# A change to a kernel

A Trainium2 kernel in raw Bass. Each change is traced through the code before it is run; then its result is given, and at the end why.

## The inputs

From the reference program:

~~~python
kernel_name = 'mk_adj_resnorm_d4_adj_r2_343e44'
~~~

The reference program's inputs, by name, type and shape:

~~~text
x: float32 [32, 256, 384]
adj: bool [32, 256, 256]
L0_gnn_W: float32 [12, 384, 32]
L0_gnn_b: float32 [32]
L0_gnn_w_src: float32 [12, 32, 1]
L0_gnn_w_dst: float32 [12, 32, 1]
L0_gnn_H_w: float32 [384, 384]
L0_gnn_H_b: float32 [384]
L1_gnn_Wq: float32 [384, 384]
L1_gnn_bq: float32 [384]
L1_gnn_Wk: float32 [384, 384]
L1_gnn_bk: float32 [384]
L1_gnn_Wv: float32 [384, 384]
L1_gnn_bv: float32 [384]
L1_gnn_Wf: float32 [384, 384]
L1_gnn_bf: float32 [384]
L2_gnn_W: float32 [12, 384, 32]
L2_gnn_b: float32 [32]
L2_gnn_w_src: float32 [12, 32, 1]
L2_gnn_w_dst: float32 [12, 32, 1]
L2_gnn_H_w: float32 [384, 384]
L2_gnn_H_b: float32 [384]
L3_gnn_W: float32 [12, 384, 32]
L3_gnn_b: float32 [32]
L3_gnn_w_src: float32 [12, 32, 1]
L3_gnn_w_dst: float32 [12, 32, 1]
L3_gnn_H_w: float32 [384, 384]
L3_gnn_H_b: float32 [384]
~~~

## The kernel

This version passes the check below. Parts that the changes do not touch are left out, as marked.

~~~python
import concourse.bass as bass
from concourse import mybir
from contextlib import ExitStack
P = 128
WSCALE = 64.0
EPS = 1e-5
NEG = 9.0e15
class Graph:
    def __init__(self, pairs, layer, half, parity):
        self.pairs, self.layer, self.half, self.p = pairs, layer, half, parity
        self.s = half * 2 + parity
    def moved(self, halves, parity):
# ... lines 13 to 15 left out
        elif isinstance(half, int) and half == self.pairs:
# ... lines 17 to 22 left out
    def before(self):
        return self.moved(-1, self.p)
# ... lines 25 to 31 left out
    def __init__(self, sem, graphs, layers, per=1):
        self.sem, self.graphs, self.layers, self.per = sem, graphs, layers, per
    def at(self, graph, k=None):
        base = sum(self.per * self.graphs for layer in self.layers if layer < graph.layer)
        if graph.layer not in self.layers:
            return base
        value = graph.s * self.per + (base + (self.per if k is None else k))
        return max(value, 0) if isinstance(value, int) else value
# ... lines 40 to 44 left out
    def at(self, graph):
        if graph.layer < 0:
            return 0
        return graph.half * 16 + (graph.layer * 16 * (self.graphs // 2) + 16)
def residual_graph_layers(nc, a, out):
# ... lines 50 to 60 left out
    LAYERS, ATT = 4, 1
    GATS = tuple(layer for layer in range(LAYERS) if layer != ATT)
# ... lines 63 to 69 left out
    with ctx:
# ... lines 71 to 100 left out
        eps_whole = sb("eps_whole", [P, NT])
        eps_half = sb("eps_half", [P, NT])
# ... lines 103 to 125 left out
        buf_c = sb("buf_c", [P, 2 * NT * C])
# ... lines 127 to 195 left out
        def normalise_factors(graph, eps):
            nc.gpsimd.wait_ge(mv_ready.sem, mv_ready.at(graph))
            nc.gpsimd.tensor_tensor(var_eps[:, :], mean_var[:, :, 1], eps, ALU.add).then_inc(veps_ready.sem, 1)
            nc.gpsimd.wait_ge(veps_ready.sem, veps_ready.at(graph))
            nc.gpsimd.tensor_tensor(rstd[:, :], var_eps[:, :], minus_half[:, :], ALU.pow)\
                .then_inc(rstd_ready.sem, 1)
            nc.gpsimd.wait_ge(rstd_ready.sem, rstd_ready.at(graph))
            nc.gpsimd.tensor_tensor(mean_rstd[:, :], mean_var[:, :, 0], rstd[:, :], ALU.mult)\
                .then_inc(mr_ready.sem, 1)
            nc.gpsimd.wait_ge(mr_ready.sem, mr_ready.at(graph))
            nc.gpsimd.tensor_tensor(shift[:, :], mean_rstd[:, :], minus_one[:, :], ALU.mult)\
                .then_inc(shift_ready.sem, 1)
        def normalise_apply(graph):
            nc.scalar.wait_ge(shift_ready.sem, shift_ready.at(graph))
            nc.scalar.wait_ge(saved.of(graph), saved.at(graph.before()))
            for t in range(NT):
                nc.scalar.activation(x_out[:, graph.p, t, :], y[:, t, :], ACT.Identity, bias=shift[:, t:t + 1],
                                     scale=rstd[:, t:t + 1]).then_inc(normed.sem, 1)
# ... lines 214 to 258 left out
        gate_ps_ready = Signal(sem("gate_ps_ready"), B, GATS, NT)
        gate_t_ready = Signal(sem("gate_t_ready"), B, GATS)
# ... lines 261 to 269 left out
        delta_ready = Signal(sem("delta_ready"), B, GATS)
        gated_ready = Signal(sem("gated_ready"), B, GATS)
# ... lines 272 to 377 left out
        def load_x(sp, g):
# ... lines 379 to 381 left out
            sp.wait_ge(xt_ready.sem, xt_ready.at(g.before()))
            src = x_dram[g.s] if g.layer == 0 else x_all[:, g.s]
            sp.dma_start(x_in[:, g.p], src).then_inc(x_loaded.of(g), 16)
        def load_res(sp, g):
            sp.wait_ge(y_ready.sem, y_ready.at(g.before()))
# ... lines 387 to 395 left out
        END = graph(LAYERS - 1, B // 2 - 1, 1)
        def exists(g):
            return 0 <= g.layer < LAYERS
        def is_gat(g):
            return g.layer in GATS
        def is_att(g):
            return g.layer == ATT
# ... lines 403 to 414 left out
        with nc.Block() as block:
# ... lines 416 to 431 left out
            def _(pool):
# ... lines 433 to 436 left out
                nc.gpsimd.memset(eps_whole[:, :], EPS)
                nc.gpsimd.memset(eps_half[:, :], EPS / 4)
# ... lines 439 to 453 left out
        with nc.Block() as block:
            @block.sync
            def _(sp):
                def step(g):
                    ahead = g.next().next()
                    if exists(ahead):
                        load_x(sp, ahead)
                    load_res(sp, g)
                    if exists(g.prev()):
# ... lines 463 to 473 left out
                store(sp, END)
                sp.wait_ge(saved.of(END.prev()), saved.at(END.prev()))
                sp.wait_ge(saved.of(END), saved.at(END))
            @block.tensor
            def _(pe):
# ... lines 479 to 550 left out
                def gat_step(g):
                    n, ahead = g.next(), g.next().next()
                    for j in range(PAIRS):
                        if exists(n):
                            if j < NT:
                                values(n, j)
                            elif j == 2:
                                transpose_th(n)
                            elif j == 3:
                                scores(n)
                            elif j == 5:
# ... lines 562 to 564 left out
                                if exists(ahead):
# ... lines 566 to 570 left out
                        if exists(n):
# ... lines 572 to 574 left out
                            elif j == 5:
# ... lines 576 to 633 left out
                def att_step(g):
                    n, b, ahead = g.next(), g.prev(), g.next().next()
                    for h in range(MH):
# ... lines 637 to 641 left out
                        if h == 1 and is_att(b):
# ... lines 643 to 654 left out
                        if h in (4, 5) and is_att(b):
# ... lines 656 to 676 left out
                def gat_to_att(g):
                    n, ahead = g.next(), g.next().next()
                    for j in range(PAIRS):
# ... lines 680 to 685 left out
                        elif j == 2:
# ... lines 687 to 689 left out
                        elif j == 4:
                            project_k(n, range(KC))
                        elif j == 5:
# ... lines 693 to 699 left out
                def att_to_gat(g):
                    n, b, ahead = g.next(), g.prev(), g.next().next()
                    for h in range(MH):
# ... lines 703 to 707 left out
                        elif h == 1:
                            transpose_att(b)
                        elif h == 2:
                            pe.wait_ge(attlo_ready.sem, attlo_ready.at(b))
                            transpose_th(n)
                        elif h == 3:
                            scores(n)
                        elif h == 4:
                            pe.wait_ge(h_sb_ready.sem, h_sb_ready.at(n))
                            project_out(b, 0)
                            project_out(b, 1)
                        elif h == 5:
                            transpose_scores(n)
                        attend(g, h)
                        if h + 2 < MH:
                            score(g, h + 2)
                    pe.wait_ge(y_ready.sem, y_ready.at(b))
                    gate(n, 0)
                    broadcast_dmax(n)
                    gate(n, 1)
                    pe.wait_ge(drel_ready.sem, drel_ready.at(n))
                    transpose_att(g)
                    pe.wait_ge(pt_lo_ready.sem, pt_lo_ready.at(g))
                    broadcast_s(n, 0)
                    broadcast_s(n, 1)
                    pe.wait_ge(gate_t_ready.sem, gate_t_ready.at(n))
                    pe.wait_ge(attlo_ready.sem, attlo_ready.at(g))
                    transpose_x(ahead)
                    project_out(g, 0)
                    project_out(g, 1)
                    pe.wait_ge(y_ready.sem, y_ready.at(g))
                for layer in range(LAYERS):
                    if layer == ATT:
                        pipeline(pe, layer, att_step, att_step, att_to_gat)
                    else:
                        pipeline(pe, layer, first if layer == 0 else gat_step, gat_step,
                                 gat_to_att if layer + 1 == ATT else gat_step)
            @block.scalar
            def _(act):
                def load_mask(g):
                    if is_att(g.before()):
                        act.wait_ge(negm_ready.sem, negm_ready.at(g.before()))
                    else:
                        act.wait_ge(w_ready.sem, w_ready.at(g.before()))
                    src = adjT_dram if is_gat(g) else adj_dram
                    act.dma_start(mask[:, g.p], src[g.s]).then_inc(mask_loaded.of(g), 16)
                def split_hi(g):
                    act.wait_ge(xt_ready.sem, xt_ready.at(g))
                    if is_att(g.before()):
                        act.wait_ge(k_ps_ready.sem, k_ps_ready.at(g.before()))
                        act.wait_ge(v_ps_ready.sem, v_ps_ready.at(g.before()))
                    else:
                        act.wait_ge(gate_ps_ready.sem, gate_ps_ready.at(g.before()))
                    nc.scalar.activation(x_hi[:, g.p], tr_ps, ACT.Copy).then_inc(hi_ready.sem, 1)
                def tanh_h(g):
                    act.wait_ge(h_ready.sem, h_ready.at(g))
                    nc.scalar.activation(th, ps_h[:, :, 0:C], ACT.Tanh, scale=1.0 / WSCALE).then_inc(th_ready.sem, 1)
                def keep_thT(g):
                    act.wait_ge(tht_ready.sem, tht_ready.at(g))
                    nc.scalar.activation(thT, tr_ps, ACT.Copy).then_inc(tht_sb_ready.sem, 1)
                def keep_h(g):
                    act.wait_ge(hb_ready.sem, hb_ready.at(g))
                    act.wait_ge(vals_ready.sem, vals_ready.at(g.prev()))
                    act.wait_ge(gvals_ready.sem, gvals_ready.at(g.prev()))
                    nc.scalar.activation(h_sb[:, :, :, 0:E], ps_h[:, :, 0:C].rearrange("p t (h e) -> p t h e", e=E), ACT.Copy)\
                        .then_inc(h_sb_ready.sem, 1)
                def exp_gd(g):
                    act.wait_ge(drel_ready.sem, drel_ready.at(g))
                    nc.scalar.activation(D[:, :, :], below[:, :, :], ACT.Exp, scale=-0.2)
                    nc.scalar.activation(G[:, :, :], below[:, :, :], ACT.Exp, scale=-0.8)
                    nc.scalar.activation(b_node[:, g.p], above[:, :, :], ACT.Exp, scale=-0.8).then_inc(gd_ready.sem, 1)
                def negate_adj(g):
                    act.wait_ge(mask_loaded.of(g), mask_loaded.at(g))
                    nc.scalar.activation(neg_adj[:, g.p], mask[:, g.p], ACT.Copy, scale=-1.0)\
                        .then_inc(neg_adj_ready.sem, 1)
                def keep_vals_hi(g):
                    act.wait_ge(v_scaled.sem, v_scaled.at(g))
                    nc.scalar.activation(vals[g.p][:, 0, :, :, 0:EV], h_sb[:, :, :, :], ACT.Copy)\
                        .then_inc(vals_hi.sem, 1)
                def keep_gvals_hi(g):
                    act.wait_ge(gv_scaled.sem, gv_scaled.at(g))
# ... lines 789 to 794 stand in the diff
                    act.wait_ge(gate_t_ready.sem, gate_t_ready.at(g))
                    nc.scalar.activation(gate4[:, g.p], gate4[:, g.p], ACT.Copy, scale=0.25, bias=0.25)\
                        .then_inc(gate_ready.sem, 1)
                def exp_z(g):
                    act.wait_ge(z_ready.sem, z_ready.at(g))
                    act.wait_ge(y_ready.sem, y_ready.at(g.prev()))
                    nc.scalar.activation(z_exp, z_flat, ACT.Exp).then_inc(zexp_ready.sem, 1)
                def gat_step(g):
                    n, b, ahead = g.next(), g.prev(), g.next().next()
                    if exists(n):
                        load_mask(n)
                    if is_gat(b):
                        exp_z(b)
                    if prepares_next(g):
                        for which in (WV, WF) if g.layer + 1 == ATT else (W, H):
                            split_weights_hi(act, g.layer + 1, which)
                    if exists(n):
                        tanh_h(n)
# ... lines 813 to 829 stand in the diff
                        last = nc.scalar.activation(qT[:, g.p, e, :], qk_ps[:, e, :], ACT.Identity,
                                                    bias=bias_col[:, 0, e:e + 1], scale=1.0 / (WSCALE * DH ** 0.5))
                    last.then_inc(q_ready.sem, 1)
                def keep_v_hi(g):
                    act.wait_ge(v_ps_ready.sem, v_ps_ready.at(g))
                    src = ps_h[:, :, 0:C].rearrange("p t (h e) -> p t h e", e=DH)
                    nc.scalar.activation(v_sb[g.p][:, 0, :, :, 0:DH], src, ACT.Copy, scale=1.0 / WSCALE)\
                        .then_inc(v_hi_ready.sem, 1)
                def exp_scores(g, h):
                    act.wait_ge(max_ready.sem, max_ready.at(g, h + 1))
                    act.wait_ge(pt_ps_ready.sem, pt_ps_ready.at(g, h - 1))
                    for t in range(NT):
                        last = nc.scalar.activation(probs[:, h % 2, t, :], ps_b[:, h % 2, t * N:(t + 1) * N],
                                                    ACT.Exp, bias=row_max[:, h % 2, t:t + 1])
                    last.then_inc(p_ready.sem, 1)
                def keep_probsT_hi(g, h):
                    act.wait_ge(pt_ps_ready.sem, pt_ps_ready.at(g, h + 1))
                    act.wait_ge(att_ps_ready.sem, att_ps_ready.at(g, h - 1))
                    nc.scalar.activation(probsT[h % 2][:, 0].rearrange("p t q -> p (t q)"), ps_b[:, h % 2, :],
                                         ACT.Copy).then_inc(pt_hi_ready.sem, 1)
                def att_split_hi(g):
                    act.wait_ge(attT_ready.sem, attT_ready.at(g))
                    act.wait_ge(out_ready.sem, out_ready.at(g.prev()))
                    nc.scalar.activation(att_hi[:, :, :], tr_ps, ACT.Copy).then_inc(atthi_ready.sem, 1)
                def att_step(g):
                    n, b, ahead = g.next(), g.prev(), g.next().next()
                    load_mask(n)
                    keep_probsT_hi(g, 0)
                    exp_scores(g, 1)
                    if is_att(b):
                        normalise_apply(b.prev())
                    else:
                        act.wait_ge(gated_ready.sem, gated_ready.at(b))
                    keep_q(n)
                    keep_probsT_hi(g, 1)
                    exp_scores(g, 2)
                    if is_att(b):
                        att_split_hi(b)
                    keep_probsT_hi(g, 2)
                    exp_scores(g, 3)
                    keep_probsT_hi(g, 3)
                    exp_scores(g, 4)
                    keep_v_hi(n)
                    keep_probsT_hi(g, 4)
                    exp_scores(g, 5)
                    split_hi(ahead)
                    if n.ends_layer():
                        act.wait_ge(v_ps_ready.sem, v_ps_ready.at(n))
                        split_weights_hi(act, n.layer + 1, W)
                        split_weights_hi(act, n.layer + 1, H)
                    keep_probsT_hi(g, 5)
                    exp_scores(n, 0)
                def first(g):
                    if g.layer == 0:
                        load_mask(g)
                        split_hi(g)
                        tanh_h(g)
                        keep_thT(g)
                        keep_h(g)
                        negate_adj(g)
                        exp_gd(g)
                        keep_vals_hi(g)
                        gate_tanh(g)
                        split_hi(g.next())
                        keep_gvals_hi(g)
                        gate_scale(g)
                    gat_step(g)
                def gat_to_att(g):
                    n, b, ahead = g.next(), g.prev(), g.next().next()
                    load_mask(n)
                    exp_z(b)
                    act.wait_ge(gate_ps_ready.sem, gate_ps_ready.at(g))
                    split_weights_hi(act, ATT, WQ)
                    split_weights_hi(act, ATT, WK)
                    keep_v_hi(n)
                    act.wait_ge(gated_ready.sem, gated_ready.at(b))
                    act.wait_ge(rows_ready, ATT + 1)
                    keep_q(n)
                    normalise_apply(b)
                    split_hi(ahead)
                    exp_z(g)
                    exp_scores(n, 0)
                def att_to_gat(g):
                    n, b, ahead = g.next(), g.prev(), g.next().next()
                    load_mask(n)
                    keep_probsT_hi(g, 0)
                    exp_scores(g, 1)
                    normalise_apply(b.prev())
                    keep_probsT_hi(g, 1)
                    exp_scores(g, 2)
                    att_split_hi(b)
                    act.wait_ge(attT_ready.sem, attT_ready.at(b))
                    tanh_h(n)
                    keep_probsT_hi(g, 2)
                    exp_scores(g, 3)
                    keep_thT(n)
                    keep_h(n)
                    keep_probsT_hi(g, 3)
                    exp_scores(g, 4)
# ... lines 929 to 935 stand in the diff
                    keep_gvals_hi(n)
                    act.wait_ge(gvals_ready.sem, gvals_ready.at(n))
                    att_split_hi(g)
                    split_hi(ahead)
# ... lines 940 to 945 stand in the diff
                    else:
                        pipeline(act, layer, first, gat_step, gat_to_att if layer + 1 == ATT else gat_step)
                exp_z(END)
                normalise_apply(END)
            @block.vector
            def _(dve):
                def split_lo(g):
                    dve.wait_ge(hi_ready.sem, hi_ready.at(g))
                    nc.vector.tensor_tensor(x_lo[:, g.p], tr_ps, x_hi[:, g.p], ALU.subtract)\
                        .then_inc(lo_ready.sem, 1)
                def keep_scores(g):
                    dve.wait_ge(sd_ps_ready.sem, sd_ps_ready.at(g))
                    nc.vector.tensor_copy(sd[:, :, :], sd_ps).then_inc(sd_ready.sem, 1)
                def max_targets(g):
                    dve.wait_ge(sdt_ready.sem, sdt_ready.at(g))
                    nc.vector.tensor_reduce(d_max[:, :], dT_ps, AX.X, ALU.max).then_inc(dmax_ready.sem, 1)
                    dve.wait_ge(dmax_ready.sem, dmax_ready.at(g))
                    nc.vector.tensor_scalar(s_pos[:, :], sT_ps, d_max[:, 0:1], 0.0, ALU.add, ALU.max)\
                        .then_inc(spos_ready.sem, 1)
                    nc.vector.tensor_scalar(d_max_diag[:, :], ident[0:HEADS, 0:HEADS], d_max[:, 0:1], None, ALU.mult)\
                        .then_inc(diag_ready.sem, 1)
                def split_s(g):
                    part = lambda q: s_parts[32 * q:32 * q + HEADS, g.p, :]
                    dve.wait_ge(spos_ready.sem, spos_ready.at(g))
                    nc.vector.tensor_copy(part(0), s_pos[:, :]).then_inc(s_hi_ready.sem, 1)
                    dve.wait_ge(s_hi_ready.sem, s_hi_ready.at(g))
                    nc.vector.tensor_tensor(part(1), s_pos[:, :], part(0), ALU.subtract).then_inc(parts_ready.sem, 1)
                def relative_scores(g):
                    dve.wait_ge(dmax_ps_ready.sem, dmax_ps_ready.at(g))
                    m = dmax_ps.rearrange("p (o h) -> p o h", o=1).to_broadcast([P, NT, HEADS])
                    nc.vector.tensor_tensor(above[:, :, :], sd[:, :, 0:HEADS], m, ALU.add).then_inc(above_ready.sem, 1)
                    nc.vector.tensor_tensor(below[:, :, :], m, sd[:, :, HEADS:2 * HEADS], ALU.subtract)
                    dve.wait_ge(above_ready.sem, above_ready.at(g))
                    nc.vector.tensor_scalar(above[:, :, :], above[:, :, :], 0.0, None, ALU.max)\
                        .then_inc(drel_ready.sem, 1)
                def weights(g, j):
                    if j == 0:
                        dve.wait_ge(mask_loaded.of(g), mask_loaded.at(g))
                        dve.wait_ge(drel_ready.sem, drel_ready.at(g))
                    dve.wait_ge(bcast_ready.sem, bcast_ready.at(g, j + 1))
                    for i in range(2):
                        h = 2 * j + i
                        dve.wait_ge(summed.sem, summed.at(g, h - NW + 1))
                        for m in range(NT):
                            last = nc.vector.scalar_tensor_tensor(
                                w_att[:, h % NW, m, :], ps_b[:, j % 2, i * N:(i + 1) * N], below[:, m, h:h + 1],
                                mask[:, g.p, m, :], op0=ALU.is_lt, op1=ALU.mult)
                        last.then_inc(w_ready.sem, 1)
                def keep_vals_lo(g):
                    dve.wait_ge(vals_hi.sem, vals_hi.at(g))
                    nc.vector.tensor_tensor(vals[g.p][:, 1, :, :, 0:EV], h_sb[:, :, :, :],
                                            vals[g.p][:, 0, :, :, 0:EV], ALU.subtract).then_inc(vals_ready.sem, 1)
                def weigh_half(g, half):
                    heads = slice(half * HALF, (half + 1) * HALF)
                    b = b_node[:, g.p, :, heads].rearrange("p t (h o) -> p t h o", o=1).to_broadcast([P, NT, HALF, EV])
                    dve.wait_ge(summed.sem, summed.at(g, (half + 1) * HALF))
                    if half == 0:
                        dve.wait_ge(tht_ready.sem, tht_ready.at(g.next()))
                    nc.vector.tensor_tensor(weighed[:, :, heads, :], sums[:, :, :, 0, :], b, ALU.mult)\
                        .then_inc(half_scaled.sem, 1)
                    dve.wait_ge(half_scaled.sem, half_scaled.at(g, half + 1))
                    nc.vector.tensor_tensor(weighed[:, :, heads, :], weighed[:, :, heads, :], sums[:, :, :, 1, :],
                                            ALU.subtract).then_inc(half_read.sem, 1)
                def gat_divide(g):
                    weigh_half(g, 1)
                    r = rden[:, :, :].rearrange("p t (h o) -> p t h o", o=1)
                    dve.wait_ge(half_read.sem, half_read.at(g))
                    nc.vector.reciprocal(r, weighed[:, :, :, E:EV]).then_inc(rden_ready.sem, 1)
                    dve.wait_ge(rden_ready.sem, rden_ready.at(g))
                    dve.wait_ge(gated_ready.sem, gated_ready.at(g.prev()))
                    nc.vector.tensor_tensor(z, weighed[:, :, :, 0:E], r.to_broadcast([P, NT, HEADS, E]), ALU.mult)\
                        .then_inc(z_ready.sem, 1)
                def elu(g):
                    dve.wait_ge(zexp_ready.sem, zexp_ready.at(g))
                    nc.vector.tensor_scalar(z_flat, z_flat, 0.0, -1.0, ALU.max, ALU.add).then_inc(zpos_ready.sem, 1)
                    dve.wait_ge(zpos_ready.sem, zpos_ready.at(g))
                    nc.vector.scalar_tensor_tensor(z_exp, z_exp, 1.0, z_flat, op0=ALU.min, op1=ALU.add)\
                        .then_inc(elu_ready.sem, 1)
                def normalise_rows(g):
                    normalise_stats(g)
                    settle(g)
                    normalise_moments(g)
                def gat_step(g):
                    n, b, ahead = g.next(), g.prev(), g.next().next()
                    if is_gat(b):
                        gat_divide(b)
                    weights(g, 1)
                    if is_gat(b):
                        elu(b)
                    for j in range(2, 5):
                        weights(g, j)
                        if j == 3:
                            weigh_half(g, 0)
                        if prepares_next(g) and j < 4:
                            which = ((WV, WF) if g.layer + 1 == ATT else (W, H))[j - 2]
# ... lines 1041 to 1059 stand in the diff
                    nc.vector.tensor_scalar(neg_mask[g.p], mask[:, g.p], -1.0, NEG, ALU.add, ALU.mult)\
                        .then_inc(negm_ready.sem, 1)
                def keep_k(g):
                    dve.wait_ge(k_ps_ready.sem, k_ps_ready.at(g))
                    for e in range(KC):
                        last = nc.vector.tensor_scalar(kT[g.p][:, e, :], qk_ps[:, e, :], 1.0 / WSCALE,
                                                       bias_col[:, 1, e:e + 1], ALU.mult, ALU.add)
                    last.then_inc(k_ready.sem, 1)
                def max_scores(g, h):
                    dve.wait_ge(s_ready.sem, s_ready.at(g, h + 1))
                    dve.wait_ge(p_ready.sem, p_ready.at(g, h - 1))
                    nc.vector.tensor_reduce(row_max[:, h % 2, :], ps_b[:, h % 2, :].rearrange("p (t k) -> p t k", t=NT),
                                            AX.X, ALU.max, negate=True).then_inc(max_ready.sem, 1)
                def keep_probsT_lo(g, h):
                    dve.wait_ge(pt_hi_ready.sem, pt_hi_ready.at(g, h + 1))
                    nc.vector.tensor_tensor(probsT[h % 2][:, 1].rearrange("p t q -> p (t q)"), ps_b[:, h % 2, :],
                                            probsT[h % 2][:, 0].rearrange("p t q -> p (t q)"), ALU.subtract)\
                        .then_inc(pt_lo_ready.sem, 1)
                def keep_v_lo(g):
                    dve.wait_ge(v_hi_ready.sem, v_hi_ready.at(g))
                    nc.vector.scalar_tensor_tensor(v_sb[g.p][:, 1, :, :, 0:DH],
                                                   ps_h[:, :, 0:C].rearrange("p t (h e) -> p t h e", e=DH),
                                                   1.0 / WSCALE, v_sb[g.p][:, 0, :, :, 0:DH],
                                                   op0=ALU.mult, op1=ALU.subtract).then_inc(v_ready.sem, 1)
                def att_divide(g):
                    dve.wait_ge(att_ps_ready.sem, att_ps_ready.at(g))
                    dve.wait_ge(attT_ready.sem, attT_ready.at(g.prev()))
                    o = ps_o[:, :, 0:MH * DV].rearrange("p t (h e) -> p t h e", e=DV)
                    r = rden[:, :, 0:MH].rearrange("p t (h o) -> p t h o", o=1)
                    nc.vector.reciprocal(r, o[:, :, :, DH:DV]).then_inc(mden_ready.sem, 1)
                    dve.wait_ge(mden_ready.sem, mden_ready.at(g))
                    nc.vector.tensor_tensor(att, o[:, :, :, 0:DH], r.to_broadcast([P, NT, MH, DH]), ALU.mult)\
                        .then_inc(att_ready.sem, 1)
                def att_split_lo(g):
                    dve.wait_ge(atthi_ready.sem, atthi_ready.at(g))
                    nc.vector.tensor_tensor(att_lo[:, :, :], tr_ps, att_hi[:, :, :], ALU.subtract)\
                        .then_inc(attlo_ready.sem, 1)
                def add_residual(g):
                    dve.wait_ge(out_ready.sem, out_ready.at(g))
                    dve.wait_ge(res_loaded.of(g), res_loaded.at(g))
                    dve.wait_ge(normed.sem, normed.at(g.prev()))
                    nc.vector.scalar_tensor_tensor(y[:, :, :], ps_h[:, :, 0:C], 1.0 / WSCALE, x_res[:, g.p],
                                                   op0=ALU.mult, op1=ALU.add).then_inc(y_ready.sem, 1)
                def ones_column(g):
                    nc.vector.memset(v_sb[g.p][:, 0, :, :, DH:DV], 1.0)
                    nc.vector.memset(v_sb[g.p][:, 1, :, :, DH:DV], 0.0)
                def att_step(g):
                    n, b, ahead = g.next(), g.prev(), g.next().next()
                    if is_att(b):
                        att_divide(b)
                    keep_probsT_lo(g, 0)
                    max_scores(g, 2)
                    if is_att(b):
                        negate_mask(n)
                    keep_probsT_lo(g, 1)
                    if is_att(b):
                        att_split_lo(b)
                    max_scores(g, 3)
                    keep_probsT_lo(g, 2)
                    if not is_att(b):
                        normalise_rows(b)
                        negate_mask(n)
                    keep_k(n)
                    max_scores(g, 4)
                    if prepares_next(g):
                        prepare_rows(dve, g.layer + 1)
                    keep_probsT_lo(g, 3)
                    keep_v_lo(n)
                    max_scores(g, 5)
                    keep_probsT_lo(g, 4)
                    split_lo(ahead)
                    if n.ends_layer():
                        dve.wait_ge(v_ps_ready.sem, v_ps_ready.at(n))
                        split_weights_lo(dve, n.layer + 1, W)
                    max_scores(n, 0)
                    keep_probsT_lo(g, 5)
                    if is_att(b):
                        add_residual(b)
                        normalise_stats(b)
                    max_scores(n, 1)
                    if is_att(b):
# ... lines 1141 to 1144 left out
                def first(g):
                    if g.layer == 0:
                        split_lo(g)
                        keep_scores(g)
                        max_targets(g)
                        split_s(g)
                        relative_scores(g)
                        weights(g, 0)
                        keep_vals_lo(g)
                        split_lo(g.next())
                    gat_step(g)
                def gat_to_att(g):
                    n, b, ahead = g.next(), g.prev(), g.next().next()
                    gat_divide(b)
                    ones_column(n)
                    weights(g, 1)
                    elu(b)
                    dve.wait_ge(gate_ps_ready.sem, gate_ps_ready.at(g))
                    split_weights_lo(dve, ATT, WQ)
                    split_weights_lo(dve, ATT, WK)
                    keep_v_lo(n)
                    for j in range(2, 5):
                        weights(g, j)
                        if j == 3:
                            weigh_half(g, 0)
                    normalise_rows(b)
                    dve.wait_ge(gvals_ready.sem, gvals_ready.at(g))
                    weights(g, 5)
                    keep_k(n)
                    negate_mask(n)
                    split_lo(ahead)
                    gat_divide(g)
                    max_scores(n, 0)
                    max_scores(n, 1)
                    elu(g)
                    ones_column(ahead)
                def att_to_gat(g):
                    n, b, ahead = g.next(), g.prev(), g.next().next()
                    att_divide(b)
                    keep_probsT_lo(g, 0)
                    max_scores(g, 2)
                    keep_probsT_lo(g, 1)
                    att_split_lo(b)
                    max_scores(g, 3)
                    keep_probsT_lo(g, 2)
                    max_scores(g, 4)
                    keep_probsT_lo(g, 3)
                    keep_scores(n)
                    max_scores(g, 5)
                    keep_probsT_lo(g, 4)
                    keep_probsT_lo(g, 5)
                    add_residual(b)
                    normalise_rows(b)
                    max_targets(n)
                    split_s(n)
                    dve.wait_ge(tht_ready.sem, tht_ready.at(n))
                    att_divide(g)
                    relative_scores(n)
                    dve.wait_ge(pt_ps_ready.sem, pt_ps_ready.at(g))
                    weights(n, 0)
                    keep_vals_lo(n)
                    att_split_lo(g)
                    add_residual(g)
                    split_lo(ahead)
                for layer in range(LAYERS):
                    if layer == ATT:
                        pipeline(dve, layer, att_step, att_step, att_to_gat)
                    else:
                        pipeline(dve, layer, first, gat_step, gat_to_att if layer + 1 == ATT else gat_step)
                gat_divide(END)
                elu(END)
                normalise_rows(END)
            @block.gpsimd
            def _(pool):
                def gat_back(g):
                    pool.wait_ge(res_loaded.of(g), res_loaded.at(g))
                    pool.wait_ge(elu_ready.sem, elu_ready.at(g))
                    nc.gpsimd.tensor_tensor(z_flat, z_exp, x_res[:, g.p], ALU.subtract)\
                        .then_inc(delta_ready.sem, 1)
                    pool.wait_ge(gate_ready.sem, gate_ready.at(g))
                    pool.wait_ge(delta_ready.sem, delta_ready.at(g))
                    nc.gpsimd.tensor_tensor(z_exp, z_flat, gate4[:, g.p], ALU.mult)\
                        .then_inc(gated_ready.sem, 1)
# ... lines 1228 to 1234 stand in the diff
                    d = D[:, :, :].rearrange("p t (h o) -> p t h o", o=1)
                    gg = G[:, :, :].rearrange("p t (h o) -> p t h o", o=1)
                    nc.gpsimd.tensor_tensor(h_sb[:, :, :, E:EV], d, wscale[:, :, :, :], ALU.mult)\
                        .then_inc(d64_ready.sem, 1)
                    nc.gpsimd.tensor_tensor(h_sb[:, :, :, 0:E], h_sb[:, :, :, 0:E],
                                            d.to_broadcast([P, NT, HEADS, E]), ALU.mult).then_inc(v_scaled.sem, 1)
                    pool.wait_ge(v_scaled.sem, v_scaled.at(g))
                    pool.wait_ge(d64_ready.sem, d64_ready.at(g))
                    if is_att(g.prev()):
# ... lines 1244 to 1249 stand in the diff
                                            vals[g.p][:, 0, :, :, EV:2 * EV], ALU.subtract).then_inc(gvals_ready.sem, 1)
                def step(g):
# ... lines 1252 to 1268 stand in the diff
            "L3_gnn_w_src", "L3_gnn_w_dst", "L3_gnn_H_w", "L3_gnn_H_b"]
def kernel(**inputs):
    import numpy as np
    import concourse.bacc as bacc
    from concourse import mybir as _mybir
    from concourse.bass_utils import run_bass_kernel_spmd
    arrays = {"x": np.asarray(inputs["x"])}
    adj = np.asarray(inputs["adj"])
    arrays["adj"] = adj
    arrays["adjT"] = adj.transpose(0, 2, 1)
    for name in _WEIGHTS:
        w = np.asarray(inputs[name])
        if name.endswith("gnn_W"):
            w = w.transpose(1, 0, 2).reshape(w.shape[1], -1)
        elif name.endswith("H_w"):
            w = w.T
        elif name.endswith(("w_src", "w_dst")):
            w = w.reshape(-1, 128).T
            name = name.replace("w_", "w")
        elif name.endswith(("bq", "bk")):
            w = w.reshape(-1, 128).T
        arrays[name] = w
    heads, e, chunks = 12, 32, 3
    p = np.arange(128)
    arrays["c_ident"] = np.eye(128, dtype=np.float32)
    arrays["c_head_of"] = np.stack([((k * 128 + p)[:, None] // e == np.arange(heads)[None]) for k in range(chunks)],
                                   axis=1).astype(np.float32)
    arrays["c_part_of"] = (p[:64, None] % 32 == np.arange(heads)[None]).astype(np.float32)
    arrays["c_row_pq"] = np.array([[0, 1, 1, 0], [1, -1, 1, 0], [0, 1, 0, 1], [1, -1, 0, 1]], np.float32)
    nc = bacc.Bacc("TRN2", target_bir_lowering=False, num_devices=1)
    args, ins = {}, {}
    for name, v in arrays.items():
        v = np.ascontiguousarray(v)
        ins[f"in_{name}"] = v
        args[name] = nc.dram_tensor(f"in_{name}", v.shape, _mybir.dt.from_np(v.dtype), kind="ExternalInput").ap()
    out = nc.dram_tensor("out_x", arrays["x"].shape, _mybir.dt.float32, kind="ExternalOutput").ap()
    residual_graph_layers(nc, args, out)
    r = run_bass_kernel_spmd(nc, [ins], core_ids=[0])
    return r.results[0]["out_x"]
~~~

## The check

Each version is built for the chip and then run in the instruction-level simulator with its race detector on. The run must end, and the outputs must be finite and agree with the reference within bounds. A version can fail by a data race, a semaphore race, a deadlock, NaN or inf, wrong values, a read of memory that it has not written, or a refusal by the build. The simulator fills memory that was never written with NaN and refuses most reads of bytes that still belong to an earlier tile.

## Change 1, to the kernel above

~~~diff
--- before.py
+++ after.py
@@ -789,6 +789,7 @@
                     nc.scalar.activation(vals[g.p][:, 0, :, :, EV:2 * EV], gvals, ACT.Copy).then_inc(gvals_hi.sem, 1)
                 def gate_tanh(g):
                     act.wait_ge(gate_ps_ready.sem, gate_ps_ready.at(g))
+                    act.wait_ge(gated_ready.sem, gated_ready.at(g.before()))
                     nc.scalar.activation(gate4[:, g.p], ps_h[:, :, 0:C], ACT.Tanh, scale=0.5 / WSCALE)\
                         .then_inc(gate_t_ready.sem, 1)
                 def gate_scale(g):
@@ -813,17 +814,17 @@
                         keep_thT(n)
                         keep_h(n)
                         negate_adj(n)
-                    if exists(b):
-                        normalise_apply(b)
                     if exists(n):
                         exp_gd(n)
-                        keep_vals_hi(n)
                         gate_tanh(n)
                     if exists(ahead):
                         split_hi(ahead)
                     if exists(n):
+                        keep_vals_hi(n)
                         keep_gvals_hi(n)
                         gate_scale(n)
+                    if exists(b):
+                        normalise_apply(b)
                 def keep_q(g):
                     act.wait_ge(q_ps_ready.sem, q_ps_ready.at(g))
                     for e in range(KC):
@@ -929,7 +930,6 @@
                     keep_probsT_hi(g, 4)
                     exp_scores(g, 5)
                     keep_probsT_hi(g, 5)
-                    normalise_apply(b)
                     exp_gd(n)
                     keep_vals_hi(n)
                     gate_tanh(n)
@@ -940,6 +940,7 @@
                     act.wait_ge(att_ps_ready.sem, att_ps_ready.at(g))
                     negate_adj(n)
                     gate_scale(n)
+                    normalise_apply(b)
                 for layer in range(LAYERS):
                     if layer == ATT:
                         pipeline(act, layer, att_step, att_step, att_to_gat)
@@ -1041,19 +1042,21 @@
                             split_weights_lo(dve, g.layer + 1, which)
                     if exists(n):
                         keep_scores(n)
-                    if exists(b):
-                        normalise_rows(b)
                     weights(g, 5)
                     if exists(n):
                         max_targets(n)
                         split_s(n)
                         relative_scores(n)
+                    if exists(b):
+                        normalise_rows(b)
+                    if exists(n):
                         if prepares_next(g):
                             prepare_rows(dve, g.layer + 1)
                         weights(n, 0)
-                        keep_vals_lo(n)
                     if exists(ahead):
                         split_lo(ahead)
+                    if exists(n):
+                        keep_vals_lo(n)
                 def negate_mask(g):
                     dve.wait_ge(mask_loaded.of(g), mask_loaded.at(g))
                     dve.wait_ge(s_ready.sem, s_ready.at(g.before()))
@@ -1228,7 +1231,6 @@
                     pool.wait_ge(gated_ready.sem, gated_ready.at(g))
                     pool.wait_ge(normed.sem, normed.at(g.prev()))
                     nc.gpsimd.tensor_tensor(y[:, :, :], z_exp, x_res[:, g.p], ALU.add).then_inc(y_ready.sem, 1)
-                    normalise_factors(g, eps_half[:, :])
                 def scale_values(g):
                     pool.wait_ge(gd_ready.sem, gd_ready.at(g))
                     pool.wait_ge(h_sb_ready.sem, h_sb_ready.at(g))
@@ -1244,6 +1246,7 @@
                         pool.wait_ge(out_ready.sem, out_ready.at(g.prev().prev()))
                     nc.gpsimd.tensor_tensor(gvals, h_sb[:, :, :, :], gg.to_broadcast([P, NT, HEADS, EV]), ALU.mult)\
                         .then_inc(gv_scaled.sem, 1)
+                def keep_gvals_lo(g):
                     pool.wait_ge(gvals_hi.sem, gvals_hi.at(g))
                     pool.wait_ge(gv_scaled.sem, gv_scaled.at(g))
                     nc.gpsimd.tensor_tensor(vals[g.p][:, 1, :, :, EV:2 * EV], gvals,
@@ -1252,17 +1255,21 @@
                     n, b = g.next(), g.prev()
                     if is_gat(b):
                         gat_back(b)
-                    elif is_att(b):
-                        normalise_factors(b, eps_whole[:, :])
                     if exists(n) and is_gat(n):
                         scale_values(n)
+                    if exists(b):
+                        normalise_factors(b, eps_half[:, :] if is_gat(b) else eps_whole[:, :])
+                    if exists(n) and is_gat(n):
+                        keep_gvals_lo(n)
                 def first(g):
                     if g.layer == 0:
                         scale_values(g)
+                        keep_gvals_lo(g)
                     step(g)
                 for layer in range(LAYERS):
                     pipeline(pool, layer, first, step, step)
                 gat_back(END)
+                normalise_factors(END, eps_half[:, :])
 _WEIGHTS = ["L0_gnn_W", "L0_gnn_b", "L0_gnn_w_src", "L0_gnn_w_dst", "L0_gnn_H_w", "L0_gnn_H_b", "L1_gnn_Wq",
             "L1_gnn_bq", "L1_gnn_Wk", "L1_gnn_bk", "L1_gnn_Wv", "L1_gnn_bv", "L1_gnn_Wf", "L1_gnn_bf", "L2_gnn_W",
             "L2_gnn_b", "L2_gnn_w_src", "L2_gnn_w_dst", "L2_gnn_H_w", "L2_gnn_H_b", "L3_gnn_W", "L3_gnn_b",
~~~

### Trace

1. Hunks, in diff order.
 - ACT `gate_tanh`: adds a wait on `gated_ready` at `g.before()`; touches `gate4[:, g.p]`.
 - ACT `gat_step`: `normalise_apply(b)` moves to the end and `keep_vals_hi(n)` moves behind `split_hi(ahead)`; touches `x_out`, `y`, `rstd`, `shift`, `vals`, `tr_ps`.
 - ACT `att_to_gat`: `normalise_apply(b)` moves from before `exp_gd(n)` to the end.
 - DVE `gat_step`: `normalise_rows(b)` moves behind `relative_scores(n)` and `keep_vals_lo(n)` behind `split_lo(ahead)`; touches `mean_var`, `y`, `vals`.
 - Pool: `normalise_factors` leaves `gat_back` and runs after `scale_values(n)`; `keep_gvals_lo` is split off and runs last. `first` and the tail gain the matching calls.

2. Added wait. With g the current graph, n = g+1, so `n.before()` is two graphs earlier, b = g-1. `gate_tanh(n)` needs `gated_ready` of b. Pool `gat_back(b)` opens pool step g and needs `elu_ready(b)`, `gate_ready(b)` and the residual. `elu(b)` is early in DVE step g and needs `exp_z(b)`, which stands before `gate_tanh(n)` on ACT. `gate_scale(b)` ran in ACT step g-2. No cycle.
 Values: in layer 0, s=0, `before` lies in layer -1, so `at` returns base 0. In layer 2, s=0 and s=1, `before` is an attention graph, and `if graph.layer not in self.layers: return base` gives B, the layer-0 total, already reached. In layer 2, s=2 the value is B+1. The wait replaces the protection of `gate4` that `normalise_apply(b)` used to give, and it covers the pool read of `gate4[:, b.p]`.

3. Cycle around `normed`? Pool `gat_back(b)` waits for `normed` at b-1, before writing `y`. That is the end of ACT step g-1. It needs `shift_ready(b-1)`, from pool step g-1, ahead of `gat_back(b)` on the pool queue. Those factors need `mv_ready(b-1)`, DVE step g-1, which needs `y_ready(b-1)`, the start of pool step g-1. Every dependency goes back or stays forward inside one step.
 Inside pool step g: `scale_values(n)` needs `gd_ready(n)`, from ACT `exp_gd(n)`, from DVE `relative_scores(n)`. DVE reaches that before `normalise_rows(b)`, and ACT before `normalise_apply(b)`. Then `normalise_factors(b)` gets `mv_ready(b)`. `keep_gvals_lo(n)` needs `vals` values from `keep_gvals_hi(n)`, which stands before `normalise_apply(b)`. The order closes.

4. `keep_vals_hi(n)` behind `split_hi(ahead)`: `split_hi(ahead)` needs `xt_ready(ahead)` from PE. PE's line for this in `gat_step` is left out. In the printed `att_to_gat` it stands after `gate_t_ready(n)` and needs no `vals` of n. In `gat_step`, ACT already issued `gate_tanh(n)` before it, so such a wait is met. Nothing printed makes the transpose wait for `vals_ready(n)`. DVE `split_lo(ahead)` needs only `hi_ready(ahead)`, and then `keep_vals_lo(n)` needs `vals_hi(n)`, next on ACT.

5. Overwrite of `vals[n.p]`: formerly `normalise_apply(b)` implied that the sums of b were done. Now `keep_vals_hi(n)` waits `v_scaled(n)`, after `gd_ready(n)`, after `drel_ready(n)`, which DVE issues after `gat_divide(b)`. That function's `weigh_half(g, 1)` waits `summed` at all heads of b. PE reads are finished. The pool write in `keep_gvals_lo(n)` has the same chain.

6. `h_sb`, `D`, `G`, `below`: `keep_h(n)` still waits `vals_ready` and `gvals_ready` of the previous graph. `exp_gd(n)` overwrites `G` after the `gv_scaled` wait of the previous `keep_gvals_hi` on ACT. `relative_scores(n)` overwrites `below` after `keep_vals_lo(g)`, whose `vals_hi` wait follows `exp_gd(g)` on ACT. All hold.

7. Could `gvals` share bytes with `y`, now that `gvals(n)` is written before `normalise_apply(b)` reads `y`? The buffer declarations are left out. The printed waits tie `gvals` to the projection operands: `out_ready.at(g.prev().prev())` before its write, and ACT's `gvals_ready.at(n)` before `att_split_hi(g)`. They point at `att_hi`/`att_lo`, not `y`. A share with `z` is not indicated either, as `gat_divide` has no `gvals` wait. The unseen declaration is the remaining risk.

8. Statistics, single buffers. `mean_var` of b is written after `y_ready(b)`, which needs `normed(b-1)`, hence the pool's `shift` and the earlier reads of `mean_var` are over. `rstd` and `shift` for b are written after `mv_ready(b)`, so after ACT read those of b-1. `normalise_factors` keeps its own waits between dependent pool instructions, as the Trainium skill's GPSIMD page asks for reads across cores. `eps_half` or `eps_whole` is filled by a memset in an earlier block.

9. `att_to_gat`. DVE `add_residual(g)` waits `normed` at b, now at the end of ACT. Between stand `exp_gd(n)`, `keep_vals_hi(n)`, `gate_tanh(n)`, `keep_gvals_hi(n)`, `gvals_ready(n)`, `att_split_hi(g)`, `split_hi(ahead)`, the `att_ps_ready` wait, `negate_adj`, `gate_scale`. `gvals_ready(n)` needs pool `normalise_factors(b)`, whose `mv_ready(b)` comes from `normalise_rows(b)` before `max_targets(n)` on DVE. `att_split_hi(g)` needs `transpose_att(g)`, fed by `att_divide(g)`. `split_hi(ahead)` needs `transpose_x(ahead)`, behind `attlo_ready(g)`, which DVE gives just before `add_residual(g)`. PE's `y_ready(g)` wait comes later. No cycle.
 The next step, layer 2 s=0, has b = last attention graph: DVE, pool (`eps_whole`) and ACT each handle it once.

10. Ends. For layer 0 s=0, b does not exist: no stats, factors or apply on any engine, and `first` calls `scale_values` then `keep_gvals_lo`. For g = END, n is absent and b is handled once by each engine; afterwards `normalise_rows(END)`, `normalise_factors(END, ...)` and `normalise_apply(END)` match. In `gat_to_att`, pool `step` still issues the factors of b for DVE's `normalise_rows(b)`. SP's store waits longer, but `load_x(ahead)` opens its step, and ACT step g-1 asks nothing of SP step g.

11. Same-engine neighbours on DVE: `normalise_rows(b)` follows `relative_scores(n)` on other buffers; `weights(n, 0)` waits `drel_ready(n)`. Semaphores keep one incrementing engine and their graph order.

12. Forecast: no fault found. The riskiest access is the earlier `keep_vals_hi(n)` / `gvals` write ahead of the normalisation of b; it closes by `pool.wait_ge(gd_ready.sem, gd_ready.at(g))`, and the `gate4` overwrite by the added `gated_ready` wait. The version should pass.

Verdict before the run: it passes the check (chance of passing: 86 in 100).

### Result

The version passed the check.

## Why change 1 passed

A near version failed with a data race:

~~~text
RaceCondition: Single-core race (core 0)
WRITE(buf_c) without proper synchronization with prior op READ(buf_c) which is Pool instruction #22, but this WRITE is only synchronized with Pool instructions through #20.
Prior Instruction I-13251 :  PL TensorTensor wait:S[delta_ready]>=1 out=[dt.float32@buf_d_set+768:[[1536, 128], [1, 768]]] in=[dt.float32@buf_d_set:[[1536, 128], [1, 768]], dt.float32@buf_c_set:[[1536, 128], [1, 768]]] op=AluOpType.mult  update:S[gated_ready]++1
[cut]
~~~

From that version to this one:

~~~diff
--- before.py
+++ after.py
@@ -790,4 +790,5 @@
                 def gate_tanh(g):
                     act.wait_ge(gate_ps_ready.sem, gate_ps_ready.at(g))
+                    act.wait_ge(gated_ready.sem, gated_ready.at(g.before()))
                     nc.scalar.activation(gate4[:, g.p], ps_h[:, :, 0:C], ACT.Tanh, scale=0.5 / WSCALE)\
                         .then_inc(gate_t_ready.sem, 1)
~~~

The easiest break is `gate4`, indexed by `g.p`, so `gate_tanh(n)` overwrites the gate of `n.before()`, which is `b` in `gat_step`. Pool's `gat_back(b)` reads that half in `nc.gpsimd.tensor_tensor(z_exp, z_flat, gate4[:, g.p], ALU.mult)`.

Before the change, `normalise_apply(b)` stood ahead of `gate_tanh(n)` on ACT. Its `shift_ready` wait came from Pool after `gated_ready`, so it also ordered the overwrite. Moving it to the end removes that cover. The remaining `gate_ps_ready` wait speaks of the new projection, not of Pool's read.

The added `act.wait_ge(gated_ready.sem, gated_ready.at(g.before()))` supplies the order directly: `gated_ready` is incremented by the reading instruction itself.

The near version lacks only this line. Its prior instruction is a Pool `mult` that reads `buf_c_set`, waits `delta_ready` at 1 and updates `gated_ready`: the first graph's gate product. The write is not printed; it is likely `gate_tanh` for the third graph (s = 2, parity 0), synchronised through Pool #20 when the read is #22.

The rule that an overwrite must wait for the other engine's completed read comes from the message; the Trainium skill's architecture page also says the engines are unordered without a semaphore.

The trace in hindsight. The forecast was right. Step 2 decided it: it names the added wait as the replacement for the cover that `normalise_apply(b)` gave `gate4`, and the near version's message supports that.

Step 4 is false where it says the printed `transpose_x(ahead)` "needs no `vals` of n". PE waits `attlo_ready.at(g)` first, and in DVE's `att_to_gat` `keep_vals_lo(n)` precedes `att_split_lo(g)`, so it does. This is harmless: there ACT still issues `keep_vals_hi(n)` before `split_hi(ahead)`. Step 11 is false where it says that semaphores keep one incrementing engine: `y_ready` is incremented on Pool in `gat_back` and on DVE in `add_residual`, and the change leaves both increments as they were.

Step 4 on PE's `gat_step`, step 7 on where `gvals` lies, and the `y_ready` wait of `normalise_stats` in steps 3 and 8 rested on left-out lines. The pass settles these for the simulated run only; a chip run is not run.

To carry over. When a block is moved later on an engine, list the buffers that its waits also protected for the instructions it used to precede, and check that each overwrite still has a wait on the reader's own semaphore, or a wait whose chain leads back to the finished read, as for `vals` in step 5.
